# A change to a kernel

A Trainium2 kernel in Tile. Each change is traced through the code before it is run; then its result is given, and at the end why.

## The inputs

The reference program's inputs, by name, type and shape:

~~~text
L0_attn_u: float32 [8, 512, 256]
L0_attn_in_proj_w: float32 [1552, 256]
L0_attn_conv_w: float32 [1024, 1, 4]
L0_attn_conv_b: float32 [1024]
L0_attn_dt_bias: float32 [8]
L0_attn_A_log: float32 [8]
L0_attn_D: float32 [8]
L0_attn_fc_D_w: float32 [8, 512]
L0_attn_norm_w: float32 [512]
L0_attn_out_proj_w: float32 [256, 512]
L0_ffn_Wr: float32 [256, 8]
L0_ffn_br: float32 [8]
L0_ffn_W1: float32 [8, 256, 1024]
L0_ffn_b1: float32 [8, 1024]
L0_ffn_W2: float32 [8, 1024, 256]
L0_ffn_b2: float32 [8, 256]
L1_attn_Wq: float32 [256, 256]
L1_attn_Wk: float32 [256, 256]
L1_attn_Wv: float32 [256, 256]
L1_attn_Wo: float32 [256, 256]
L1_attn_W_down_kv: float32 [256, 64]
L1_attn_W_up_k: float32 [64, 256]
L1_attn_W_up_v: float32 [64, 256]
L1_ffn_router_w: float32 [8, 256]
L1_ffn_router_b: float32 [8]
L1_ffn_experts_inter: float32 [7, 256, 1024]
L1_ffn_experts_out: float32 [7, 1024, 256]
~~~

## The kernel

This version passes the check below. Parts that the changes do not touch are left out, as marked.

~~~python
import itertools
from contextlib import ExitStack
import concourse.bass as bass
import concourse.tile as tile
from concourse import mybir
from concourse._compat import with_exitstack
from concourse.masks import make_identity
FP = mybir.dt.float32
I32 = mybir.dt.int32
AF = mybir.ActivationFunctionType
ALU = mybir.AluOpType
AX = mybir.AxisListType
PSUM = bass.MemoryType.PSUM
DRAM = bass.MemoryType.DRAM
P = 128
B, S, DM = 8, 512, 256
NT = B * S
NTILE = NT // P
TPB = S // P
KC = DM // P
EPS = 1e-5
DI, NH, HD, DS = 512, 8, 64, 128
# ... lines 23 to 25 left out
NE, FF = 8, 1024
FC = FF // P
NBLK = (NT + NE * (P - 1)) // P
CAP = NT // NE
NE1 = NE - 1
NSLOT1 = NE1 * CAP
HALF = CAP // 2
DW = DM + 2 * NE
AH, AD, DL = 16, 16, 64
VW = AH * (AD + 1) + 16
# ... lines 36 to 43 left out
def tile_kernel(ctx: ExitStack, tc: tile.TileContext, t, out: bass.AP):
    nc = tc.nc
    V, A, G, T, Y = nc.vector, nc.scalar, nc.gpsimd, nc.tensor, nc.sync
    const = ctx.enter_context(tc.tile_pool(name="const", bufs=1))
    dram = ctx.enter_context(tc.tile_pool(name="dram", bufs=1, space=DRAM))
    def ctile(name, shape, dtype=FP, pool=None):
        return (pool or const).tile(shape, dtype, name=name, tag=name)
    def load(name, shape, pool=None):
        w = ctile("w_" + name, shape, pool=pool)
        Y.dma_start(out=w, in_=t[name])
        return w
    ident = ctile("ident", [P, P])
    make_identity(nc, ident)
    ones = ctile("ones", [P, P])
    G.memset(ones, 1.0)
    def triangle(name, op, cm, step):
        m = ctile(name, [P, P])
        G.affine_select(out=m, in_=ones, pattern=[[step, P]], compare_op=op, fill=0.0, base=0, channel_multiplier=cm)
# ... lines 62 to 66 left out
    pidx = ctile("pidx", [P, 1])
    G.iota(pidx, pattern=[[0, 1]], base=0, channel_multiplier=1, allow_small_or_imprecise_dtypes=True)
    iota_e = ctile("iota_e", [P, NE])
    G.iota(iota_e, pattern=[[1, NE]], base=-NE, channel_multiplier=0, allow_small_or_imprecise_dtypes=True)
    iota_t = ctile("iota_t", [P, NTILE])
    G.iota(iota_t, pattern=[[P, NTILE]], base=0, channel_multiplier=0, allow_small_or_imprecise_dtypes=True)
    zero = ctile("zero", [P, DW])
    G.memset(zero, 0.0)
    xd0 = dram.tile([NBLK * P, DM], FP, name="xd0", tag="xd0")
    yd0 = dram.tile([NBLK * P, DM], FP, name="yd0", tag="yd0")
    xd1 = dram.tile([NSLOT1, DW], FP, name="xd1", tag="xd1")
    x1 = dram.tile([NT + P, DM], FP, name="x1", tag="x1")
    xtd = dram.tile([B, P, KC, S], FP, name="xtd", tag="xtd")
    exd = dram.tile([4, P, P], FP, name="exd", tag="exd")
    EDGE = P // NH
    fdd = dram.tile([B, NH, S], FP, name="fdd", tag="fdd")
    xn1 = dram.tile([NT, DM], FP, name="xn1", tag="xn1")
    xtd1 = dram.tile([B, P, KC, S], FP, name="xtd1", tag="xtd1")
    def rows_of(src, b):
        return src[b * S : (b + 1) * S, :].rearrange("(c p) d -> p c d", p=P)
    def clear(dst, rows, lo, hi):
        n = rows // P
# ... lines 89 to 92 left out
    def norm_and_project(x_of, xn, xT_of, w_proj, n_proj, proj, pool, bank):
        for b in range(B):
# ... lines 95 to 107 left out
            xT = xT_of(b)
            for k in range(KC):
# ... lines 110 to 112 left out
                A.copy(xT[:, k, :], tp)
            pp = bank("pp", [P, TPB, n_proj], 1)
            for c in range(TPB):
                for k in range(KC):
                    T.matmul(
                        pp[:, c, :], xT[:, k, c * P : (c + 1) * P], w_proj[:, k, :],
# ... lines 119 to 159 left out
    def ranks(pool, bank, mask, hold):
        flat = mask.rearrange("p t e -> p (t e)")
        both = bank("both", [P, 2, NTILE * NE], 1)
        T.matmul(both[:, 0, :], row_lt, flat, start=True, stop=True)
        T.matmul(both[:, 1, :], ones, flat, start=True, stop=True)
# ... lines 165 to 169 left out
        while sh < NTILE:
# ... lines 171 to 174 left out
            sh *= 2
        rank = pool.tile(E3, FP, name="rk_r", tag="rk_r")
        V.tensor_tensor(rank, cum, total, ALU.subtract)
        V.tensor_tensor(rank, rank, pre, ALU.add)
        n = pool.tile([P, NE], FP, name="rk_n", tag="rk_n")
        V.tensor_copy(n, cum[:, NTILE - 1, :])
        return rank, n
    def slots_of(pool, oh, where, tag):
        pick = pool.tile(E3, FP, name="so_p", tag="so_p")
        V.tensor_tensor(pick, oh, where, ALU.mult)
# ... lines 185 to 220 stand in the diff
    m2 = l0.enter_context(tc.tile_pool(name="m2", bufs=2))
    mp = l0.enter_context(tc.tile_pool(name="mp", bufs=1, space=PSUM))
    xs = ctx.enter_context(ExitStack())
    xn = xs.enter_context(tc.tile_pool(name="x0", bufs=1, side="right")).tile(
        [P, NTILE, DM], FP, name="xn0", tag="xn0"
    )
    r0 = ExitStack()
    r0p = r0.enter_context(tc.tile_pool(name="r0", bufs=2))
    r0b = r0.enter_context(tc.tile_pool(name="r0b", bufs=1))
    us = {}
    def ask(b):
        us[b] = m1.tile([P, TPB, DM], FP, name="u", tag="u", bufs=2)
        Y.dma_start(out=us[b], in_=rows_of(t["u"], b))
    ask(0)
    w_small = load("w_small", [P, KC, 2 * NH + NE], l0c)
    ask(1)
    dt_bias = load("dt_bias", [P, 2 * NH], l0c)
    a_log = load("a_log", [P, 2 * NH], l0c)
    br = load("br", [P, NE], l0c)
    conv_w = load("conv_w", [P, NXBC, 4], l0c)
    conv_b = load("conv_b", [P, NXBC], l0c)
    d_rep = load("d_rep", [P, HC], l0c)
    d_col = load("d_col", [NH, 1], l0c)
    fcd = load("fcd", [P, HC, 32], l0c)
    norm_w = load("norm_w", [P, HC], l0c)
    w_in = ctile("w_in", [P, KC, 2 * P * HC + NXBC * P - DI], pool=l0c)
    w_out = ctile("w_out", [P, HC, DM], pool=l0c)
    V.tensor_scalar(conv_w, conv_w, 0.5, None, ALU.mult)
    V.tensor_scalar(conv_b, conv_b, 0.5, None, ALU.mult)
    share = ctile("share", [P, 1], pool=l0c)
    G.memset(share, 1.0 / (32 * DI))
    LOW, MSK = (row_gt, row_lt), (row_le, row_ge)
    TRI = [l0c.tile([P, HP2], FP, name=f"half{d}", tag=f"half{d}") for d in range(2)]
    for d in range(2):
        for q in range(2):
            r = slice(q * HP2, (q + 1) * HP2)
            G.tensor_copy(TRI[d][r, :], MSK[d][r, r])
    pick = ctile("pick", [P, NH], pool=l0c)
# ... lines 259 to 265 left out
    gate = ctile("gate", [P, NTILE])
    slot0 = ctile("slot0", [P, NTILE], I32)
# ... lines 268 to 271 left out
    def bank(name, shape, tag="gen"):
        return mp.tile(shape, FP, name=name, tag=("e", "s")[tag] if isinstance(tag, int) else tag, bufs=2)
    def row(name):
        return m2.tile([P, S], FP, name=name, tag="row", bufs=8)
    proj = r0b.tile([P, NTILE, 2 * NH + NE], FP, name="proj0", tag="proj0")
    def steps():
        pool, big = r0p, r0b
        xTs = {}
        def keep(b):
            Y.dma_start(out=xtd[b], in_=xTs[b])
        def x_of(b):
# ... lines 283 to 286 left out
            n = NBLK // B + 1
            clear(xd0, NBLK * P, b * n, min(NBLK, (b + 1) * n))
            if b == 3:
                Y.dma_start(out=w_in, in_=t["w_in"])
            if b == 5:
                Y.dma_start(out=w_out, in_=t["w_out"])
            return us[b]
        def xT_of(b):
            xTs[b] = m2.tile([P, KC, S], FP, name="xT", tag="xT")
            return xTs[b]
        norm_and_project(x_of, xn, xT_of, w_small, 2 * NH + NE, proj, pool, bank)
        keep(B - 1)
# ... lines 299 to 301 left out
        A.activation(u, u, AF.Exp, scale=-1.0)
# ... lines 303 to 317 left out
        for d in range(2):
            of = slice(d * NH, (d + 1) * NH)
            V.tensor_tensor(da[:, d], dt[:, :, of], bc(ea[:, of], 1, [P, NTILE, NH]), ALU.mult)
    def route0():
        big = r0b
        _, pr = softmax_experts(big, proj[:, :, 2 * NH :], br)
# ... lines 324 to 349 left out
        G.iota(iota_b, pattern=[[1, NBLK]], base=0, channel_multiplier=0, allow_small_or_imprecise_dtypes=True)
# ... lines 351 to 358 left out
        for i in range(NTILE):
            one = G.indirect_dma_start(
# ... lines 361 to 363 left out
            for other in sent:
                tc.declare_no_dep(one.ins, other.ins, reason="rows go to slots of their own")
            sent.append(one)
            if i % 2:
                yield
    def decays():
# ... lines 370 to 377 left out
        for d in range(2):
            r = slice(d * HP2, (d + 1) * HP2)
# ... lines 380 to 384 left out
    def edges():
# ... lines 386 to 394 left out
        Y.dma_start(out=exd.rearrange("g p l -> p g l"), in_=e8)
    steps()
    l1c = tl = w_r = rb = w_q = w_o = w_uk = w_uv = w_kv = band = slot1 = iota_n = proj1 = vt0 = qk0 = r1b = noop = None
# ... lines 398 to 400 left out
    with ExitStack() as es:
        p1, p2, psum = m1, m2, mp
# ... lines 403 to 407 left out
        def fetch(j, *names):
            if j < NBLK:
                for name in names:
                    n, bufs = {"xd": (DM, 3), "w1": (KC * FF, 2), "w2": (FC * DM, 2), "b12": (FC + DM, 2)}[name]
                    w = held[name, j] = e2.tile([P, n], FP, name=name, tag=name, bufs=bufs)
                    if name == "xd":
                        Y.dma_start(out=w, in_=xd0[j * P : (j + 1) * P, :])
                    else:
                        G.indirect_dma_start(
# ... lines 417 to 420 left out
        def blocks():
            nonlocal e2
            r0.close()
            xs.close()
            e2 = es.enter_context(tc.tile_pool(name="e2", bufs=2, side="right"))
            def turned(j):
                xd = held.pop(("xd", j))
# ... lines 428 to 431 left out
                A.copy(xdT, tp)
# ... lines 433 to 439 left out
            for j in range(NBLK):
                xdT, (w1, w2, b12) = nxt, (held.pop((name, j)) for name in ("w1", "w2", "b12"))
                hT = [e2.tile([P, FC // 2, P], FP, name="hT", tag="hT", bufs=2) for _ in range(2)]
                for half in range(2):
                    hp = bank("h_ps", [P, FC // 2, P], "e")
                    for i in range(FC // 2):
                        f = half * FC // 2 + i
# ... lines 447 to 451 left out
                    for i in range(FC // 2):
                        f = half * FC // 2 + i
# ... lines 454 to 464 left out
                for f in range(FC):
                    T.matmul(
                        yp, hT[f // 4][:, f % 4, :], w2[:, f * DM : (f + 1) * DM], start=(f == 0), stop=(f == FC - 1)
# ... lines 468 to 472 left out
                V.tensor_tensor(yo, yp, b12[:, FC:], ALU.add)
                Y.dma_start(out=yd0[j * P : (j + 1) * P, :], in_=yo)
# ... lines 475 to 477 left out
        def late():
            asked = {}
            def ask(b, c):
                if c == 0:
                    x = tl.tile([P, TPB, DM], FP, name="xr", tag="xr", bufs=2)
                    Y.dma_start(out=x, in_=rows_of(x1, b))
                    asked[b] = (x, [])
                yg = tl.tile([P, DM], FP, name="yg", tag="yg", bufs=8)
                asked[b][1].append(yg)
                G.indirect_dma_start(
# ... lines 488 to 491 left out
            yield from second_weights()
            shape = [P, TPB]
            for b in range(B):
                while batch_done <= b:
                    yield
                if b not in asked:
                    for c in range(TPB):
                        ask(b, c)
                        if b < B - 1 or c == TPB - 1:
                            yield
                x, yg = asked[b]
                def ahead(c):
                    if (b + 1 in asked) if c else (b + 1 < B and batch_done > b + 1):
                        ask(b + 1, c)
                mv = tl.tile([P, TPB, 2], FP, name="mv1", tag="mv1", bufs=2)
                for c in range(TPB):
                    i = b * TPB + c
                    V.scalar_tensor_tensor(x[:, c, :], yg[c], gate[:, i : i + 1], x[:, c, :], ALU.mult, ALU.add)
                    st = tl.tile([P, 6], FP, name="st1", tag="st1", bufs=4)
                    V.bn_stats(st, x[:, c, :])
                    V.bn_aggr(mv[:, c, :], st)
                    if c == 1:
                        ahead(0)
                        yield
                ve = tl.tile(shape, FP, name="ve1", tag="ve1")
                V.tensor_scalar(ve, mv[:, :, 1], EPS, None, ALU.add)
                ahead(1)
                yield
                Y.dma_start(out=rows_of(x1, b), in_=x)
                sq = root(tl, ve, shape)
                ahead(2)
                yield
                rs = newton(tl, ve, sq, shape)
                xn = tl.tile([P, TPB, DM], FP, name="xn", tag="xn")
                for c in range(TPB):
                    V.tensor_scalar(xn[:, c, :], x[:, c, :], mv[:, c, 0:1], rs[:, c : c + 1], ALU.subtract, ALU.mult)
                ahead(3)
                yield
                Y.dma_start(out=rows_of(xn1, b), in_=xn)
                xT = tl.tile([P, KC, S], FP, name="xT1", tag="xT1")
                for k in range(KC):
                    tp = late_bank("tp1", [P, S])
                    for c in range(TPB):
                        T.transpose(tp[:, c * P : (c + 1) * P], xn[:, c, k * P : (k + 1) * P], ident)
                    A.copy(xT[:, k, :], tp)
                    yield
                Y.dma_start(out=xtd1[b], in_=xT)
                pp = late_bank("pp1", [P, TPB, NE])
                for c in range(TPB):
                    for k in range(KC):
                        T.matmul(
                            pp[:, c, :], xT[:, k, c * P : (c + 1) * P], w_r[:, k, :],
                            start=(k == 0), stop=(k == KC - 1),
                        )
# ... lines 546 to 553 stand in the diff
                    )
        def second_weights():
            nonlocal l1c, tl, w_r, rb, w_q, w_o, w_uk, w_uv, w_kv, band, slot1, iota_n, proj1, vt0, qk0
            es.close()
            l1c = ctx.enter_context(tc.tile_pool(name="l1c", bufs=1, side="right"))
            tl = tls.enter_context(tc.tile_pool(name="tl", bufs=1, side="right"))
            w_r = load("w_r", [P, KC, NE], l1c)
# ... lines 561 to 577 stand in the diff
                band, pattern=[[1, NBAND]], base=P - S, channel_multiplier=-1, allow_small_or_imprecise_dtypes=True
            )
            w_kv = ctile("w_kv", [P, KC, DL], pool=l1c)
            both = tl.tile([P, 2, KC, DM], FP, name="w_kt", tag="xr", bufs=2)
            Y.dma_start(out=both[:, 0], in_=t["w_kt"])
            Y.dma_start(out=both[:, 1], in_=t["w_vt"])
            w_dn = ctile("w_dn", [P, KC, DL], pool=tl)
            Y.dma_start(out=w_dn, in_=t["w_dn"])
            yield
            A.activation(band, band, AF.Abs)
            A.activation(band, band, AF.Exp, scale=-DECAY)
            V.tensor_tensor(both[:, 0], both[:, 0], both[:, 1], ALU.add)
            yield
            wp = bank("wp", [P, KC, DL], "e")
# ... lines 592 to 597 left out
            V.tensor_copy(w_kv, wp)
            yield
        def chain(parts):
            def piece():
                part, *args = parts.pop(0)
# ... lines 603 to 605 left out
        class Batch:
            def __init__(self, b):
                self.b = b
            def load(self):
                self.xT = p2.tile([P, KC, S], FP, name="xT", tag="xT")
                Y.dma_start(out=self.xT, in_=xtd[self.b])
            def project(self, o):
                pj = bank("pj", [P, S])
                for k in range(KC):
                    T.matmul(
                        pj, w_in[:, k, o * P : (o + 1) * P], self.xT[:, k, :], start=(k == 0), stop=(k == KC - 1)
                    )
                return pj
            def conv(self, q, out_):
                pj = self.project(HC + q)
# ... lines 621 to 631 left out
            def x_part(self, q):
                if q == 0:
                    self.x = p1.tile([P, HC, S], FP, name="x", tag="x")
                return self.conv(q, self.x[:, q, :])
            def bc_part(self, q):
                if q == 0:
                    self.bc = p2.tile([P, NXBC - HC, S], FP, name="bc", tag="bc")
                return self.conv(HC + q, self.bc[:, q, :])
            def skip(self):
# ... lines 641 to 644 left out
                A.copy(four, fp)
                def rest():
# ... lines 647 to 650 left out
                    Y.dma_start(out=fdd[self.b], in_=fd[:NH, :])
                return rest
            def ask(self, k):
                if k == 0:
                    self.fr = {}
                self.fr[k] = p2.tile([P, S], FP, name="fr", tag="fr")
                for i in range(2):
                    Y.dma_start(
                        out=self.fr[k][HD * i : HD * (i + 1), :], in_=bc(fdd[self.b, 2 * k + i, :], 0, [HD, S])
                    )
            def start(self):
                self.yT = p2.tile([P, HC, S], FP, name="yT", tag="yT")
# ... lines 663 to 666 left out
                def second(k):
                    y, x = self.yT[:, k, :], self.x[:, k, :]
                    for to, of in ((slice(1, S), slice(0, S - 1)), (slice(0, S - 1), slice(1, S))):
                        V.scalar_tensor_tensor(y[:, to], x[:, of], d_rep[:, k : k + 1], y[:, to], ALU.mult, ALU.add)
                return chain([(p, k) for k in range(HC) for p in (first, second)])
            def tokens(self, c):
                if c == 0:
                    self.xdt, self.b_tok = {}, {}
                i, cols = self.b * TPB + c, slice(c * P, (c + 1) * P)
# ... lines 676 to 679 left out
                A.copy(xt, xp)
                for d in range(2):
                    xdt = self.xdt[c, d] = p2.tile([P, DI], FP, name="xdt", tag="xdt", bufs=8)
                    G.tensor_tensor(heads(xdt), heads(xt), bc(dt[:, i, d * NH : (d + 1) * NH], 2, HP), ALU.mult)
                def b_part():
# ... lines 685 to 688 left out
                    bt = self.b_tok[c] = p2.tile([P, 2, P], FP, name="b_tok", tag="b_tok", bufs=5)
                    A.copy(bt[:, need[0] : need[-1] + 1, :], bp[:, need[0] : need[-1] + 1, :])
                return b_part
            def z_part(self, o):
                if o == 0:
                    self.z = p1.tile([P, HC, S], FP, name="z", tag="z")
                pj = self.project(o)
# ... lines 696 to 698 left out
            def gate(self):
                self.u = p1.tile([P, TPB, DM], FP, name="u", tag="u", bufs=2)
                Y.dma_start(out=self.u, in_=rows_of(t["u"], self.b))
# ... lines 702 to 706 left out
            def squares(self):
                ps = bank("ss", [P, S])
                for k in range(HC):
                    T.matmul(ps[32 * k : 32 * k + 32, :], ones[:, :32], self.z[:, k, :], start=True, stop=True)
                self.ss = row("ssr")
                A.copy(self.ss, ps)
            def scale(self):
                ps = bank("sm", [P, TPB])
                for c in range(TPB):
                    T.matmul(ps[:, c : c + 1], self.ss[:, c * P : (c + 1) * P], share, start=True, stop=True)
                shape = [P, TPB]
                ms = p2.tile(shape, FP, name="ms", tag="ms")
                def mean():
                    V.tensor_scalar(ms, ps, EPS, None, ALU.add)
                    return square_root
                def square_root():
                    sq = root(p2, ms, shape)
                    def rest():
                        self.rs = newton(p2, ms, sq, shape)
                    return rest
                return mean
            def output(self, c):
# ... lines 729 to 733 left out
                def add():
                    x = self.u[:, c, :]
                    V.scalar_tensor_tensor(x, op, self.rs[:, c : c + 1], x, ALU.mult, ALU.add)
                    if c == TPB - 1:
                        Y.dma_start(out=rows_of(x1, self.b), in_=self.u)
                return add
        class Chunk:
            def __init__(self, n):
# ... lines 742 to 744 left out
                self.cols = slice(self.c * P, (self.c + 1) * P)
                self.first, self.last = self.step == 0, self.step == TPB - 1
            def prepare(self):
                d = self.d
                self.au = p1.tile(HH, FP, name="au", tag="au")
                G.tensor_tensor(self.au, bc(da[:, d, self.i, :], 2, HH), bc(TRI[d], 1, HH), ALU.mult)
                if not self.first:
                    self.ex = p2.tile([P, HC, P], FP, name="ex", tag="ex", bufs=3)
                    at = self.i % EDGE * NH
                    for i in range(2):
                        Y.dma_start(
# ... lines 756 to 758 left out
            def segments(self):
                seg = psum.tile([P, 2, NH, HP2], FP, name="seg", tag="seg", bufs=1)
                for q in range(2):
                    r = slice(q * HP2, (q + 1) * HP2)
# ... lines 763 to 766 left out
                self.mt = p2.tile(H3, FP, name="mt", tag="mt")
# ... lines 768 to 831 left out
        N = len(chunk)
        pending = []
        def slot(work=None):
# ... lines 835 to 862 left out
        with tc.manual_schedule(engines=ENGINES):
            def others(n):
                b, j = n // 8, n % 8
                now, past, next_ = batch[b], batch.get(b - 1), batch.get(b + 1)
                work = []
# ... lines 868 to 881 left out
                elif j == 5:
                    put(next_, "bc_part", 1), put(now, "z_part", 0), put(now, "z_part", 1)
                elif j == 6:
                    put(next_, "bc_part", 2), put(next_, "bc_part", 3), put(now, "z_part", 2)
                else:
                    if b + 2 < B:
                        batch[b + 2].load()
                    put(next_, "tokens", 0), put(next_, "tokens", 3), put(now, "z_part", 3)
                return work
            rows, rest = itertools.chain(route0(), blocks()), late()
            def fill(n):
                for _ in range(n):
                    if next(rows, "end") == "end":
                        next(rest, None)
            for n in range(N):
                batch_done = n // 8 - (n % 8 < 5)
                work = others(n)
                now = chunk[n]
# ... lines 900 to 902 left out
                ahead = chunk[n + 1] if n + 1 < N else None
                def turn():
                    slot(work.pop(0) if work else None)
                if ahead:
                    ahead.segments()
# ... lines 908 to 910 left out
                if n % 8 == 5 and next_:
                    pending.append(beginning)
                fill(1)
                if ahead:
                    ahead.cross(range(NH // 2))
                now.inside()
                if ahead:
                    ahead.cross(range(NH // 2, NH))
                turn()
                fill(1)
                now.before()
                if ahead:
                    ahead.pairs(batch[ahead.b])
                fill(1)
                turn()
                now.behind()
                if ahead:
                    ahead.weigh()
                fill(1)
                while work:
# ... lines 931 to 937 left out
                if n % 8 == 3 and n // 8 < NE1:
# ... lines 939 to 942 left out
            last = batch[B - 1]
            pending.append(last.gate())
            while pending:
# ... lines 946 to 955 left out
            batch_done = B
# ... lines 957 to 960 left out
    with tc.tile_pool(name="a1", bufs=1) as p1, tc.tile_pool(name="a2", bufs=2) as p2, tc.tile_pool(
        name="ap", bufs=1, space=PSUM
    ) as psum, ExitStack() as es:
        def bank(name, shape):
            return psum.tile(shape, FP, name=name, tag="bank", bufs=1)
        late_bank = bank
        r1s = ExitStack()
        def route1():
            nonlocal r1b, noop
            tls.close()
            big = r1b = r1s.enter_context(tc.tile_pool(name="r1b", bufs=1, side="right"))
# ... lines 972 to 991 left out
            rank, _ = ranks(
# ... lines 993 to 995 left out
            V.tensor_tensor(noop, pr[:, :, NE1], mask[:, :, NE1], ALU.mult)
# ... lines 997 to 999 left out
            G.memset(valid[:, :, NE1 : NE1 + 1], 0.0)
# ... lines 1001 to 1009 left out
        def expert_rows(e, half):
            at = slice(e * CAP + half * HALF, e * CAP + (half + 1) * HALF)
            xd = e2.tile([P, 2, DW], FP, name="e_xd", tag="e_rows")
            Y.dma_start(out=xd, in_=xd1[at, :].rearrange("(c p) d -> p c d", p=P))
            return xd
        def expert_w1(e):
            w1 = e1.tile([P, KC, FF], FP, name="e_w1", tag="e_w1")
            Y.dma_start(out=w1, in_=t["ei"][e])
            return w1
        def experts():
            w1, xd = expert_w1(0), expert_rows(0, 0)
            yield
            for e in range(NE1):
                w2 = e1.tile([P, FC, DM], FP, name="e_w2", tag="e_w2")
                Y.dma_start(out=w2, in_=t["eo"][e])
                for half in range(2):
# ... lines 1026 to 1030 left out
                    A.copy(xdT, tp)
# ... lines 1032 to 1037 left out
                    to = e2.tile([P, 2], I32, name="e_to", tag="e_to")
                    V.tensor_copy(to, none)
                    yield
                    hT = e1.tile([P, FC, HALF], FP, name="e_hT", tag="e_hT")
                    for f in range(FC):
# ... lines 1043 to 1051 left out
                    elif e + 1 < NE1:
                        w1, xd = expert_w1(e + 1), expert_rows(e + 1, 0)
                    yo = e2.tile([P, 2, DM], FP, name="e_yo", tag="e_yo")
                    for c in range(2):
                        yp = bank("e_yp", [P, DM])
                        for f in range(FC):
                            T.matmul(
                                yp, hT[:, f, c * P : (c + 1) * P], w2[:, f, :], start=(f == 0), stop=(f == FC - 1)
                            )
                            if f % 2 == 1 and f < FC - 1:
                                yield True
                        A.mul(yo[:, c, :], yp, share[:, c : c + 1])
                        G.indirect_dma_start(
                            out=x1, out_offset=bass.IndirectOffsetOnAxis(ap=to[:, c : c + 1], axis=0),
                            in_=yo[:, c, :], in_offset=None, bounds_check=NT + P - 1, oob_is_err=True,
                            compute_op=ALU.add,
                        )
                        yield
        def spread(rows, got, n, by=None):
            for g in range(4):
# ... lines 1072 to 1095 stand in the diff
                b, c = i // TPB, i % TPB
                if c == 0 and b + 2 < B:
                    ask_rows(b + 2)
                if c == 0:
                    V.tensor_copy(to_send[b][:, :, DM : DM + NE], to_send["shares"][:, i : i + TPB, :])
                    V.tensor_copy(to_send[b][:, :, DM + NE :], bc(iota_n[:, i : i + TPB], 2, [P, TPB, NE]))
                x = to_send[b][:, c, :]
                at = turn(r1b, i)
                for k in range(2):
                    one = G.indirect_dma_start(
                        out=xd1, out_offset=bass.IndirectOffsetOnAxis(ap=at[:, k : k + 1], axis=0),
                        in_=x, in_offset=None, bounds_check=NSLOT1 - 1, oob_is_err=False,
                    )
                    for other in sent:
                        tc.declare_no_dep(one.ins, other.ins, reason="rows go to slots of their own")
                    sent.append(one)
# ... lines 1112 to 1114 left out
        def ask_rows(b):
            to_send[b] = r1b.tile([P, TPB, DW], FP, name="xs", tag="xs", bufs=B)
            Y.dma_start(out=to_send[b][:, :, :DM], in_=rows_of(xn1, b))
        def turn(pool, i):
            at = pool.tile([P, 2], I32, name="at", tag="at", bufs=6)
            V.tensor_copy(at, slot1[:, i, :])
            return at
        class Ending:
            def __init__(self, b, c, op, held):
                self.i, self.c, self.op, (self.oT, self.os) = b * TPB + c, c, op, held
                self.at = slice(c * P, (c + 1) * P)
            def out(self):
                self.last = p2.tile([P, P], FP, name="osq", tag="osq")
                A.copy(self.last, self.op[:, self.at])
            def divide(self):
# ... lines 1130 to 1133 left out
                sm = p2.tile([P, 8], FP, name="smq", tag="smq")
                V.reciprocal(sm, tq[:, :, AD])
                self.oq = p2.tile([P, 8, AD], FP, name="oq", tag="oq")
                V.tensor_tensor(self.oq, tq[:, :, :AD], bc(sm, 2, [P, 8, AD]), ALU.mult)
            def back(self):
                tp = psum.tile([P, P], FP, name="tb", tag="s_ps", bufs=4)
                T.transpose(tp, self.oq.rearrange("p h d -> p (h d)"), ident)
                A.copy(self.oT[:, 1, self.at], tp)
            def project(self):
                fp = psum.tile([P, DM], FP, name="finq", tag="s_ps", bufs=4)
                for j in range(KC):
                    T.matmul(fp, self.oT[:, j, self.at], w_o[:, j, :], start=(j == 0), stop=(j == KC - 1))
                V.tensor_tensor(x_sb[:, self.i, :], x_sb[:, self.i, :], fp, ALU.add)
                Y.dma_start(out=out[self.i * P : (self.i + 1) * P, :], in_=x_sb[:, self.i, :])
        def finish(b, oT):
            for c in range(TPB):
# ... lines 1150 to 1152 left out
                fo = p2.tile([P, DM], FP, name="fo", tag="fo")
                A.copy(fo, fp)
# ... lines 1155 to 1160 left out
        def send(b):
            G.dma_start(out=rows_of(out, b), in_=x_sb[:, b * TPB : (b + 1) * TPB, :])
        def combine():
            for b in range(B):
                G.dma_start(out=x_sb[:, b * TPB : (b + 1) * TPB, :], in_=rows_of(x1, b), accum_op=ALU.add)
# ... lines 1166 to 1169 left out
        class Step:
            def __init__(self, b, g, c, inputs):
                self.b, self.g, self.c = b, g, c
                self.q, self.k, self.v = inputs["q"][g], inputs["k"][g], inputs["v"]
            def scores(self):
                cols = slice(self.c * P, (self.c + 1) * P)
                at = S - P - self.c * P
                sp = [psum.tile([P, S], FP, name="s_ps", tag="s_ps", bufs=4) for _ in range(4)]
                for i in range(4):
                    r = slice(32 * i, 32 * i + AD)
                    T.matmul(sp[i], self.q[r, cols], self.k[r, :], start=True, stop=True)
                self.p = [p2.tile([P, S], FP, name="s1", tag="s1", bufs=12) for _ in range(4)]
                mx = p2.tile([P, 4], FP, name="mx", tag="mx", bufs=4)
                self.ng = p2.tile([P, 4], FP, name="ng", tag="ng", bufs=4)
                for i in range(4):
                    V.tensor_scalar(self.p[i], sp[i], -CLAMP, CLAMP, ALU.max, ALU.min)
                for i in range(4):
                    V.tensor_tensor_reduce(
                        out=self.p[i], in0=self.p[i], in1=band[:, at : at + S], scale=1.0,
                        scalar=-3.0e38, op0=ALU.mult, op1=ALU.max, accum_out=mx[:, i : i + 1],
                    )
                V.tensor_scalar(self.ng, mx, -1.0, None, ALU.mult)
            def exps(self, heads):
                for i in heads:
                    A.activation(self.p[i], self.p[i], AF.Exp, bias=self.ng[:, i : i + 1])
            def transpose(self, pT, heads):
                cc = self.c % 2
                for i in heads:
                    pp = psum.tile([P, TPB, P], FP, name="p_ps", tag="p_ps", bufs=2)
                    for k in range(TPB):
                        T.transpose(pp[:, k, :], self.p[i][:, k * P : (k + 1) * P], ident)
                    A.copy(pT[i][:, :, cc * P : (cc + 1) * P], pp)
            def values(self, pT, op):
                half = self.c // 2
                for k in range(TPB):
                    for i in range(4):
                        h = 4 * self.g + i
                        T.matmul(
                            op[32 * i : 32 * i + 32, half * 2 * P : (half + 1) * 2 * P],
                            self.v[:, k, h * (AD + 1) : h * (AD + 1) + 32], pT[i][:, k, :],
                            start=(k == 0), stop=(k == TPB - 1),
                        )
        def divide(b, g, op, od, rd, held):
            os = p1.tile([P, S], FP, name="os", tag="row", bufs=2)
            A.copy(os, op)
            if b == B - 1 and g == 2:
                held.append(os)
                return
            Y.dma_start(out=od[g].rearrange("i r s -> (i r) s"), in_=os)
# ... lines 1219 to 1222 left out
            if j == 0:
                held.append(p1.tile([P, KC, S], FP, name="oT", tag="oT"))
            oT = held[0]
            sm = p2.tile([P, 32], FP, name="sm", tag="sm")
            for gg in range(2):
                Y.dma_start(out=oT[64 * gg : 64 * gg + 64, j, :], in_=od[2 * j + gg, :, :AD, :])
                Y.dma_start(
                    out=sm[64 * gg : 64 * gg + 64, :],
                    in_=od[2 * j + gg, :, AD, :].rearrange("i (p f) -> i p f", f=32),
                )
            yield
            V.reciprocal(sm, sm)
            Y.dma_start(out=rd[8 * j : 8 * j + 8, :].rearrange("h (p f) -> (h p) f", f=32), in_=sm)
            rb = p1.tile([P, S], FP, name="rb", tag="row", bufs=2)
            Y.dma_start(out=rb, in_=bc(rd[8 * j : 8 * j + 8, :], 1, [8, AD, S]))
            yield
            yield
            V.tensor_tensor(oT[:, j, :], oT[:, j, :], rb, ALU.mult)
# ... lines 1241 to 1257 stand in the diff
                for _ in range(k):
# ... lines 1259 to 1266 stand in the diff
                            half_done.clear()
                        return True
                    except StopIteration:
# ... lines 1270 to 1276 stand in the diff
                if late_left:
                    last_rows(LATE[n])
                    return
                if next(routing, "end") != "end":
                    return
                for _ in range(2):
                    if next(sends, "end") == "end" and ready is None:
                        ready = n
                        r1s.close()
                        e1 = es.enter_context(tc.tile_pool(name="f1", bufs=1, side="right"))
                        e2 = es.enter_context(tc.tile_pool(name="f2", bufs=2, side="right"))
                        work = experts()
                        next(work)
            steps = [(b, g, c) for b in range(B) for g in range(4) for c in range(TPB)]
            N = len(steps)
# ... lines 1292 to 1316 stand in the diff
                for chain in list(chains):
                    if next(chain, "end") == "end":
                        chains.remove(chain)
                if ready is not None and n == ready + 3:
                    idle.append(work)
                begun = n >= 1
                if begun:
                    fill()
                if 1 <= n <= N:
                    done[n - 1].exps((0, 1))
                m = n - 2
                if m >= 0 and m % 2 == 0 and m >= 2:
# ... lines 1329 to 1334 left out
                    elif s.c == TPB - 1:
                        chains.append(divide(s.b, s.g, s_op, *s.scratch))
                        next(chains[-1], None)
                    if begun:
                        fill()
                if 0 <= m < N:
                    if m % 2 == 0:
                        s_pT = [p2.tile([P, TPB, 2 * P], FP, name="pT", tag="pT", bufs=5) for _ in range(4)]
# ... lines 1343 to 1362 left out
            for _ in rows:
# ... lines 1364 to 1366 left out
            for one in tails[:2]:
                one.project()
            for part in ("divide", "back", "project"):
                for one in tails[2:]:
                    getattr(one, part)()
            while fill() or chains:
                for chain in list(chains):
                    if next(chain, "end") == "end":
                        chains.remove(chain)
            for _ in rows:
                pass
def layout(i):
    import numpy as np
    def rows(w):
        return w.reshape(-1, P, w.shape[-1]).transpose(1, 0, 2)
    def cols(v):
        return v.reshape(-1, P).T
# ... lines 1384 to 1387 left out
    a = {
        "u": i["L0_attn_u"].reshape(NT, DM),
        "w_in": rows(w_in[:, :n_in]),
        "w_small": rows(np.concatenate([w_in[:, n_in:], i["L0_ffn_Wr"]], axis=1)),
        "w_out": rows(i["L0_attn_out_proj_w"].T),
        "norm_w": cols(i["L0_attn_norm_w"]),
        "conv_w": rows(i["L0_attn_conv_w"].reshape(-1, 4)),
        "conv_b": cols(i["L0_attn_conv_b"]),
        "d_rep": cols(np.repeat(i["L0_attn_D"], HD)),
        "d_col": i["L0_attn_D"].reshape(NH, 1),
        "fcd": rows(np.pad(i["L0_attn_fc_D_w"].T, ((0, 0), (0, 32 - NH)))),
# ... lines 1399 to 1401 left out
        "w1": i["L0_ffn_W1"].reshape(NE, KC, P, FF).transpose(0, 2, 1, 3).reshape(NE * P, KC * FF),
        "w2": i["L0_ffn_W2"].reshape(NE, FC, P, DM).transpose(0, 2, 1, 3).reshape(NE * P, FC * DM),
        "b12": np.concatenate([
            i["L0_ffn_b1"].reshape(NE, FC, P).transpose(0, 2, 1).reshape(NE * P, FC), np.repeat(i["L0_ffn_b2"], P, 0),
        ], axis=1),
        "w_r": rows(i["L1_ffn_router_w"].T),
        "rb": every(i["L1_ffn_router_b"]),
        "w_q": rows(i["L1_attn_Wq"]),
        "w_kt": rows(i["L1_attn_Wk"].T),
        "w_vt": rows(i["L1_attn_Wv"].T),
# ... lines 1412 to 1418 stand in the diff
    return {k: np.ascontiguousarray(v) for k, v in a.items()}
def build(arrays):
    import concourse.bacc as bacc
    nc = bacc.Bacc("TRN2", target_bir_lowering=False, num_devices=1)
    t = {
        k: nc.dram_tensor(f"in_{k}_dram", v.shape, mybir.dt.from_np(v.dtype), kind="ExternalInput").ap()
        for k, v in arrays.items()
    }
    out = nc.dram_tensor("out_0_dram", (NT, DM), FP, kind="ExternalOutput").ap()
    with tile.TileContext(nc) as tc:
        tile_kernel(tc, t, out)
    return nc
def kernel(**inputs):
    import numpy as np
    from concourse.bass_utils import run_bass_kernel_spmd
    arrays = layout({k: np.asarray(v) for k, v in inputs.items()})
    nc = build(arrays)
    r = run_bass_kernel_spmd(nc, [{f"in_{k}_dram": v for k, v in arrays.items()}], core_ids=[0])
    return r.results[0]["out_0_dram"].reshape(B, S, DM)
~~~

## The check

Each version is built for the chip and then run in the instruction-level simulator with its race detector on. The run must end, and the outputs must be finite and agree with the reference within bounds. A version can fail by a data race, a semaphore race, a deadlock, NaN or inf, wrong values, a read of memory that it has not written, or a refusal by the build. The simulator fills memory that was never written with NaN and refuses most reads of bytes that still belong to an earlier tile. Tile gives a tile its slot at its first write; tiles of one tag take their slots in the order in which the code first writes them, while other ready work may be reordered; a deadlock over slots is found when the kernel is built.

## Change 1, to the kernel above

~~~diff
--- before.py
+++ after.py
@@ -185,36 +185,48 @@
         s = pool.tile([P, NTILE], FP, name="so_s" + tag, tag="so_s" + tag)
         V.tensor_reduce(s, pick, AX.X, ALU.add)
         return s
-    def project(xT, lat, flat, vt, rows, bank, spread=None):
-        lp = bank("lp", [DL, S])
+    HS = S // 2
+    SIDES = [(i, slice(i * DL, (i + 1) * DL)) for i in range(2)]
+    def project(xT, lat, flat, vt, rows, bank):
+        lp = bank("lp", [P, HS])
         for k in range(KC):
-            T.matmul(lp, w_kv[:, k, :], xT[:, k, :], start=(k == 0), stop=(k == KC - 1))
-        A.copy(lat[:DL, :], lp)
+            for i, r in SIDES:
+                T.matmul(
+                    lp[r, :], w_kv[:, k, :], xT[:, k, i * HS : (i + 1) * HS], start=(k == 0), stop=(k == KC - 1)
+                )
+        A.copy(lat, lp)
         yield
-        for n in ("q", "k"):
-            fl = flat(n)
+        fl = flat("q")
+        for o in range(KC):
+            ps = bank("qp", [P, S])
+            for k in range(KC):
+                T.matmul(ps, w_q[:, k, o * P : (o + 1) * P], xT[:, k, :], start=(k == 0), stop=(k == KC - 1))
+            A.mul(fl[:, o, :], ps, 1.0 / 16.0)
+            yield
+        Y.dma_start(out=rows["q"].rearrange("(o p) s -> p o s", p=P), in_=fl)
+        fl = flat("k")
+        for i, r in SIDES:
+            ps = bank("kp", [P, KC, HS])
             for o in range(KC):
-                ps = bank(n + "p", [P, S])
-                if n == "q":
-                    for k in range(KC):
-                        T.matmul(
-                            ps, w_q[:, k, o * P : (o + 1) * P], xT[:, k, :], start=(k == 0), stop=(k == KC - 1)
-                        )
-                    A.mul(fl[:, o, :], ps, 1.0 / 16.0)
-                else:
-                    T.matmul(ps, w_uk[:, o * P : (o + 1) * P], lat[:DL, :], start=True, stop=True)
-                    A.copy(fl[:, o, :], ps)
-                yield
-            Y.dma_start(out=rows[n].rearrange("(o p) s -> p o s", p=P), in_=fl)
-            if spread:
-                spread(n)
-        for c in range(TPB):
-            vp = bank("vp", [P, VW])
-            T.matmul(vp, lat[:, c * P : (c + 1) * P], w_uv, start=True, stop=True)
-            A.copy(vt[:, c, :], vp)
-            yield
+                T.matmul(ps[:, o, :], w_uk[r, o * P : (o + 1) * P], lat[r, :], start=True, stop=True)
+            A.copy(fl[:, :, i * HS : (i + 1) * HS], ps)
+            yield
+        Y.dma_start(out=rows["k"].rearrange("(o p) s -> p o s", p=P), in_=fl)
+        for i, r in SIDES:
+            vp = bank("vp", [P, 2, AH * AD])
+            for c in range(2):
+                T.matmul(vp[:, c, :], lat[r, c * P : (c + 1) * P], w_uv[r, :], start=True, stop=True)
+            A.copy(
+                vt[:, 2 * i : 2 * i + 2, : AH * (AD + 1)].rearrange("p t (h e) -> p t h e", e=AD + 1)[:, :, :, :AD],
+                vp.rearrange("p t (h e) -> p t h e", e=AD),
+            )
+            yield
+    def with_ones(vt):
+        G.memset(vt[:, :, : AH * (AD + 1)].rearrange("p t (h e) -> p t h e", e=AD + 1)[:, :, :, AD:], 1.0)
+        G.memset(vt[:, :, AH * (AD + 1) :], 0.0)
+        return vt
     def rows_qk():
-        return {n: dram.tile([DM, S], FP, name=n + "d", tag=n + "d", bufs=2) for n in ("q", "k")}
+        return {n: dram.tile([DM, S], FP, name=n + "d", tag=n + "d", bufs=B) for n in ("q", "k")}
     l0 = ctx.enter_context(ExitStack())
     l0c = l0.enter_context(tc.tile_pool(name="l0c", bufs=1))
     m1 = l0.enter_context(tc.tile_pool(name="m1", bufs=1))
@@ -546,8 +558,7 @@
                 yield
                 V.tensor_copy(proj1[:, b * TPB : (b + 1) * TPB, :], pp)
                 if b == 0:
-                    lat = tl.tile([DL + 1, S], FP, name="lat", tag="lat")
-                    G.memset(lat[DL : DL + 1, :], 1.0)
+                    lat = tl.tile([P, HS], FP, name="lat", tag="lat")
                     yield from project(
                         xT, lat, lambda n: tl.tile([P, KC, S], FP, name=n + "c", tag="xn"), vt0, qk0,
                         lambda name, shape: bank(name, shape, "e"),
@@ -561,17 +572,16 @@
             rb = load("rb", [P, NE], l1c)
             w_q = load("w_q", [P, KC, DM], l1c)
             w_o = load("w_o", [P, KC, DM], l1c)
-            w_uk = load("w_uk", [DL, DM], l1c)
-            w_uv = ctile("w_uv", [DL + 1, VW], pool=l1c)
-            G.memset(w_uv, 0.0)
-            hv = w_uv[:, : AH * (AD + 1)].rearrange("p (h e) -> p h e", e=AD + 1)
-            Y.dma_start(out=hv[:DL, :, :AD], in_=t["w_uv"])
-            G.memset(hv[DL : DL + 1, :, AD : AD + 1], 1.0)
+            w_uk = ctile("w_uk", [P, DM], pool=l1c)
+            w_uv = ctile("w_uv", [P, AH * AD], pool=l1c)
+            for _, r in SIDES:
+                Y.dma_start(out=w_uk[r, :], in_=t["w_uk"])
+                Y.dma_start(out=w_uv[r, :], in_=t["w_uv"])
             slot1 = ctile("slot1", [P, NTILE, 2], I32, l1c)
             iota_n = ctile("iota_n", [P, NTILE], pool=l1c)
             G.iota(iota_n, pattern=[[P, NTILE]], base=-NT, channel_multiplier=1, allow_small_or_imprecise_dtypes=True)
             proj1 = ctile("proj1", [P, NTILE, NE], pool=l1c)
-            vt0 = ctile("vt0", [P, TPB, VW], pool=l1c)
+            vt0 = with_ones(ctile("vt0", [P, TPB, VW], pool=l1c))
             qk0 = rows_qk()
             band = ctile("band", [P, NBAND], pool=l1c)
             G.iota(
@@ -1072,24 +1082,45 @@
                 wide = p2.tile([P, S], FP, name=n + "T", tag=n + "T", bufs=6)
                 for i in range(4):
                     h = 4 * g + i
-                    to, of = wide[32 * i : 32 * i + AD, :], rows[n][h * AD : (h + 1) * AD, :]
+                    to, of = wide[32 * i : 32 * i + AD, :], rows[h * AD : (h + 1) * AD, :]
                     if by:
                         by.dma_start(out=to, in_=of)
                     else:
                         loads.append((to, of))
-                got[n].append(wide)
+                got.append(wide)
         loads = []
         def load_some(k):
             for to, of in loads[:k]:
                 Y.dma_start(out=to, in_=of)
             del loads[:k]
-        def inputs_of(b, xT, got):
-            rows = rows_qk()
-            got["v"] = p2.tile([P, TPB, VW], FP, name="vt", tag="vt")
-            yield from project(
-                xT, lat, lambda n: p1.tile([P, KC, S], FP, name=n + "c", tag="qkc"), got["v"], rows, bank,
-                lambda n: spread(rows, got, n),
-            )
+        kept = {}
+        def inputs():
+            xT = {}
+            def ask_xT(b):
+                if b < B:
+                    xT[b] = p2.tile([P, KC, S], FP, name="xT", tag="xT")
+                    Y.dma_start(out=xT[b], in_=xtd1[b])
+            ask_xT(1)
+            for b in range(1, B):
+                if b + 1 < B - 1:
+                    ask_xT(b + 1)
+                elif b == B - 1:
+                    ask_xT(b)
+                    yield
+                rows = rows_qk()
+                yield from project(
+                    xT.pop(b), lat, lambda n: p1.tile([P, KC, S], FP, name=n + "c", tag="qkc"), vt1, rows, bank
+                )
+                vd = dram.tile([P, TPB, VW], FP, name="vd", tag="vd", bufs=B)
+                Y.dma_start(out=vd, in_=vt1)
+                kept[b] = (rows, vd)
+        def inputs_of(b):
+            rows, vd = kept.pop(b)
+            got = {"q": [], "k": [], "v": p2.tile([P, TPB, VW], FP, name="vt", tag="vt")}
+            Y.dma_start(out=got["v"], in_=vd)
+            for n in ("q", "k"):
+                spread(rows[n], got[n], n)
+            return got
         def send_rows():
             sent = []
             for i in range(NTILE):
@@ -1241,17 +1272,23 @@
             yield
             if g == 3:
                 urgent.insert(0, finish(b, oT))
-        lat = p1.tile([DL + 1, S], FP, name="lat", tag="lat")
-        G.memset(lat[DL : DL + 1, :], 1.0)
+        lat = p1.tile([P, HS], FP, name="lat", tag="lat")
+        vt1 = with_ones(p1.tile([P, TPB, VW], FP, name="vt1", tag="vt1"))
         with tc.manual_schedule(engines=ENGINES):
             got = {"q": [], "k": [], "v": vt0}
-            spread(qk0, got, "q", Y)
-            spread(qk0, got, "k", A)
+            spread(qk0["q"], got["q"], "q", Y)
+            spread(qk0["k"], got["k"], "k", A)
             finished, combined = set(), set()
-            urgent, idle, chains = [], [], []
+            urgent, ahead, idle, chains = [], [inputs()], [], []
+            WORK = NE1 * 2 * (1 + FC + 2 * FC // 2)
+            LAST = 118
+            spent = 0
+            def due():
+                return WORK * (n - ready - 2) / (LAST - ready - 2)
             rows, routing, sends, work, ready, e1 = combine(), route1(), send_rows(), None, None, None
             LATE = (2, 2, 2, 2, 2)
             half_done = []
+            early = 0
             late_left = True
             def last_rows(k):
                 nonlocal late_left
@@ -1259,8 +1296,11 @@
                     if next(rest, "end") == "end":
                         late_left = False
             def fill():
-                while queue := half_done or urgent or idle:
+                nonlocal spent, early
+                while queue := half_done or urgent or (early and ahead) or (idle if idle and spent < due() else []):
                     try:
+                        early -= queue is ahead
+                        spent += queue[0] is work
                         if next(queue[0]):
                             half_done[:] = queue[:1]
                         else:
@@ -1270,7 +1310,7 @@
                         queue.pop(0)
                 return False
             def more():
-                if ready is not None and n > ready + 3:
+                if spent == WORK:
                     next(rows, None)
             def follow():
                 nonlocal work, ready, e1, e2
@@ -1292,25 +1332,22 @@
             last_rows(1)
             done = []
             tails = []
-            inputs = {0: got}
             for n in range(N + 3):
                 if n < N:
                     b, g, c = steps[n]
-                    if (g, c) == (0, 3) and b + 1 < B:
-                        xT = p2.tile([P, KC, S], FP, name="xT", tag="xT")
-                        Y.dma_start(out=xT, in_=xtd1[b + 1])
-                    if (g, c) == (1, 2) and b + 1 < B:
-                        inputs[b + 1] = {"q": [], "k": []}
-                        urgent.append(inputs_of(b + 1, xT, inputs[b + 1]))
+                    if (g, c) == (2, 0) and b + 1 < B:
+                        got = inputs_of(b + 1)
                     if (g, c) == (0, 0):
+                        now_in = got
                         od = dram.tile([4, 4, 32, S], FP, name="od", tag="od", bufs=2)
                         rd = dram.tile([AH, S], FP, name="rd", tag="rd", bufs=2)
                         scratch = (od, rd, [])
-                    now = Step(b, g, c, inputs[b])
+                    now = Step(b, g, c, now_in)
                     now.scratch = scratch
                     done.append(now)
                     now.scores()
                 load_some(6)
+                early = 2
                 if n == N + 1:
                     for one in tails:
                         one.back()
@@ -1412,7 +1449,7 @@
         "w_o": rows(i["L1_attn_Wo"]),
         "w_dn": rows(i["L1_attn_W_down_kv"]),
         "w_uk": i["L1_attn_W_up_k"],
-        "w_uv": i["L1_attn_W_up_v"].reshape(DL, AH, AD),
+        "w_uv": i["L1_attn_W_up_v"].reshape(DL, AH * AD),
         "ei": i["L1_ffn_experts_inter"].reshape(NE1, KC, P, FF).transpose(0, 2, 1, 3),
         "eo": i["L1_ffn_experts_out"].reshape(NE1, FC, P, DM).transpose(0, 2, 1, 3),
     }
~~~

### Trace

1. The hunks in order.
- `project`: `lp` becomes [128, 256], one sequence half per 64 partitions; `lat` is [128, 256]; `kp` is [128, 2, 256] and `vp` [128, 2, 256]; `with_ones` is new; DRAM tags `qd`, `kd` get `bufs=B`.
- `late`: `lat` reshaped, its memset removed.
- `second_weights`: `w_uk`, `w_uv` are loaded twice, into partitions 0-63 and 64-127; `vt0` passes through `with_ones`.
- `spread` takes one tensor and one list; new generator `inputs()` projects batches 1-7 through the single tile `vt1` into DRAM `vd` (`bufs=B`) and records `kept[b]`; `inputs_of(b)` pops `kept[b]`.
- Set-up: `lat`, `vt1`, `ahead`, `WORK`, `LAST`, `due()`, `early`.
- `fill` and `more`: new queue order; `combine` is stepped when `spent == WORK`.
- Main loop: `inputs_of(b + 1)` at (g, c) = (2, 0); `early = 2` on each step.
- `layout`: `w_uv` is [64, 256].

2. `lp`. The issue order is (k0, i0), (k0, i1), (k1, i0), (k1, i1), with `start=(k == 0)`. Does the second start clear the first group's bits? The Trainium skill, "PSUM — Partial Sum Buffer", says a first matmul clears the bank only on the 32-partition quadrants that it writes. `lp[0:64]` covers quadrants 0-1 and `lp[64:128]` quadrants 2-3, so both groups accumulate. Both contract over 128 partitions, so they are column tiles, not different row tiles. `A.copy(lat, lp)` reads 128 × 256 values, all written. Side i holds tokens 256·i to 256·i+255.

3. `kp` and `vp`. Side 1 uses `w_uk[64:128]` and `lat[64:128]`: both operands start at partition 64, a row tile other than side 0's. Can two row tiles write one bank at once? Each side calls `bank(...)` for a tile of its own, 2 × 256 × 4 = 2048 bytes, exactly one bank. With `bufs=1` in the second phase, side 1's tile takes the slot only after `A.copy` has read side 0's, and that copy waits for side 0's matmuls. Within a tile every matmul has `start=True, stop=True` on its own columns, so nothing accumulates and cleared bits do no harm. `fl[:, :, i*HS:(i+1)*HS]` over i = 0, 1 covers all 512 columns before the store.

4. `vt`. Side i, chunk c gives tokens 256·i + 128·c, stored at index 2i + c, which is the token tile. The copy writes columns h·17 to h·17+15; `with_ones` writes h·17+16 (1.0) and 272-287 (0.0). All 288 columns are written before `Y.dma_start(out=vd, in_=vt1)`. The old code made the same ones through the extra row of `lat`. `values` reads up to 15·17+32 = 287. `vt1` is one tile, and its rewrite for batch b+1 is a tracked write after the read by the `vd` store.

5. When is `kept[b]` set? `project` yields 1 + 2 + 2 + 2 = 7 times; `kept[b]` is set on the call after the last yield, so `kept[1]` at call 8, `kept[2]` at 15, `kept[6]` at 43, and with the extra yield `kept[7]` at 51. `early = 2` allows two calls a step, when `urgent` and `half_done` are empty. Two `fill()` sites are printed: one on every n ≥ 1, one on even m ≥ 2. `inputs_of(1)` runs at n = 8. The printed sites give 7 calls (n = 1-7) plus 2 (n = 4, 6), which is 9, at most 2 a step; `urgent` is empty until the first `finish`. 9 ≥ 8, so the pop finds its key. After that about 24 calls arrive per 16 steps against 7 needed plus `finish`.

6. Does `inputs` read `xtd1[b]` before `late` has traced its store? Reads come at call 1 (batches 1, 2), call 8 (3), 15 (4), 22 (5), 29 (6), 43 (7). At two calls a step these fall no earlier than n = 1, 4, 8, 11, 15, 22. `late_left` drains through `last_rows(1)` and `LATE`, five steps of two, indexed by n, so `late` ends by about n = 5; with 11 calls left it is inside batch 7, whose body has about nine yields plus the asks. Batches 1-6 are stored before the phase and batch 7 long before n = 22. The call of `follow` is in left-out lines.

7. Shared PSUM tag `bank` (`bufs=1`). `project` yields only after each tile's reader is issued. `late` holds `pp` across a `yield` before `V.tensor_copy(proj1..., pp)`, while `inputs` now allocates `bank` from n = 1. Can that deadlock? If a `project` tile falls between the write of `pp` and its copy, TensorE waits for the slot, and the slot needs the VectorE copy traced one step later, behind `scores` operations whose matmuls are traced before that step's first `fill()`. That is a wait and not a cycle, even under a manual schedule. Whether TensorE waits there depends on where the pause falls. `last_rows` takes pairs after one single call; the last pair must hold the call that ends the generator. If the final two calls are "matmuls, yield" and "copy, end", both fall in one pair: `LATE` has five entries and `LATE[5]` would fail, so the end comes by call 11; with the end at call 11, calls 10 and 11 form the pair at n = 4. The exact count rests on left-out lines, and an end at call 10 would split them.

8. Experts. Per half, by the printed yields: one yield, the `f` loop (taken as 8, its yields left out), then 2 × (3 + 1) = 8; 17 × 14 = 238. `WORK` = 7·2·(1 + 8 + `2*8//2` = 8) = 238, which agrees. The first `next(work)` is outside `fill`, so counted call 238 ends at the last yield, after the last scatter into `x1` is traced. `more` then steps `combine`. Call 239 raises `StopIteration` with `spent` 239; it needs 238 < `due()`, that is n > 118, after which `more` stops. The remaining rows are taken by `for _ in rows`. `due()` is reached only with `idle` non-empty, so `ready` is set. `half_done` comes first in the queue, so an open `e_yp` group is finished before `project` takes the bank. In the final `while fill()`, n = 130 gives `due()` above 238, so it drains.

9. SBUF tags. `xT` has 2 slots: the load for b+1 waits for batch b−1's readers, all traced earlier. `vt` has 2 slots: at n = 16b+8 the slot of batch b−1 is long released. `qT`, `kT` (6 slots) are allocated at n = 16b+8 and written through `loads`, 6 a step: q tiles g0-g3 first. Live then are g2, g3 of batch b plus four new, 6 in all; g0 and g1 were last read by n = 16b+7. All 32 loads are issued in six steps, before n = 16b+16. DRAM tags hold 8 tiles for 8 and 7 uses. Growth is `vt1`, 4608 bytes, less 1 KiB each from `lat`; the total cannot be formed.

10. Forecast. No printed line gives a certain fault. The open risk is the left-out lines that finish batches after `combine`. The riskiest new access is the row tile at partition 64 writing PSUM, closed by `ps = bank("kp", [P, KC, HS])` inside the side loop. The version is expected to pass.

Verdict before the run: it passes the check (chance of passing: 66 in 100).

### Result

The version passed the check. It also gave the right result on a Trainium2 chip.

## Why change 1 passed

A near version failed with a data race:

~~~text
PsumBankConflict: PSUM bank conflict (core 0): PE WRITE(kp_7719) and the earlier PE WRITE(kp_7719) both use PSUM bank 1, partitions 0-31, and nothing orders them: the earlier instruction is PE instruction #2535 and engine PE is only synchronized with PE instructions through #2519. PSUM collision: two Tensor Engine matmuls from different row tiles (stationary operands at SBUF partitions 0 and 64, tiling mode 64x128) write the same PSUM bank quadrant (partitions 0-127 and 0-127) without ordering. The PE array runs different row tiles of one tiling mode concurrently; on trn2 this is NRT error 1004 (PSUM_COLLISION) at 4 or more fp32 columns per matmul and silently wrong sums at 1-2 columns.
[cut]
~~~

From that version to this one:

~~~diff
--- before.py
+++ after.py
@@ -197,29 +197,26 @@
         A.copy(lat, lp)
         yield
-        for n in ("q", "k"):
-            fl = flat(n)
+        fl = flat("q")
+        for o in range(KC):
+            ps = bank("qp", [P, S])
+            for k in range(KC):
+                T.matmul(ps, w_q[:, k, o * P : (o + 1) * P], xT[:, k, :], start=(k == 0), stop=(k == KC - 1))
+            A.mul(fl[:, o, :], ps, 1.0 / 16.0)
+            yield
+        Y.dma_start(out=rows["q"].rearrange("(o p) s -> p o s", p=P), in_=fl)
+        fl = flat("k")
+        for i, r in SIDES:
+            ps = bank("kp", [P, KC, HS])
             for o in range(KC):
-                ps = bank(n + "p", [P, S])
-                if n == "q":
-                    for k in range(KC):
-                        T.matmul(
-                            ps, w_q[:, k, o * P : (o + 1) * P], xT[:, k, :], start=(k == 0), stop=(k == KC - 1)
-                        )
-                    A.mul(fl[:, o, :], ps, 1.0 / 16.0)
-                else:
-                    for i, r in SIDES:
-                        T.matmul(
-                            ps[:, i * HS : (i + 1) * HS], w_uk[r, o * P : (o + 1) * P], lat[r, :],
-                            start=True, stop=True,
-                        )
-                    A.copy(fl[:, o, :], ps)
-                yield
-            Y.dma_start(out=rows[n].rearrange("(o p) s -> p o s", p=P), in_=fl)
-        for c in range(2):
+                T.matmul(ps[:, o, :], w_uk[r, o * P : (o + 1) * P], lat[r, :], start=True, stop=True)
+            A.copy(fl[:, :, i * HS : (i + 1) * HS], ps)
+            yield
+        Y.dma_start(out=rows["k"].rearrange("(o p) s -> p o s", p=P), in_=fl)
+        for i, r in SIDES:
             vp = bank("vp", [P, 2, AH * AD])
-            for i, r in SIDES:
-                T.matmul(vp[:, i, :], lat[r, c * P : (c + 1) * P], w_uv[r, :], start=True, stop=True)
+            for c in range(2):
+                T.matmul(vp[:, c, :], lat[r, c * P : (c + 1) * P], w_uv[r, :], start=True, stop=True)
             A.copy(
-                vt[:, c::2, : AH * (AD + 1)].rearrange("p t (h e) -> p t h e", e=AD + 1)[:, :, :, :AD],
+                vt[:, 2 * i : 2 * i + 2, : AH * (AD + 1)].rearrange("p t (h e) -> p t h e", e=AD + 1)[:, :, :, :AD],
                 vp.rearrange("p t (h e) -> p t h e", e=AD),
             )
~~~

The exposed place is the K and V up-projection in `project`. Side 0 takes `w_uk[r, ...]` and `lat[r, :]` from partition 0, side 1 from partition 64: two row tiles, each writing all 128 PSUM partitions.

The rule comes from the Trainium skill, "PSUM — Partial Sum Buffer": different row tiles may not write one bank at the same time and software must order them, while column tiles may share a bank. The message states the row-tile part of this rule.

The near version called `ps = bank(n + "p", [P, S])` once per `o` and ran `for i, r in SIDES` inside it, so both row tiles wrote one bank at disjoint columns. The message names that pair: two PE writes of `kp_7719`, bank 1, operands at partitions 0 and 64. Its `vp[:, i, :]` had the same form and would likely have collided next (not run).

Here `ps = bank("kp", [P, KC, HS])` and `vp = bank("vp", [P, 2, AH * AD])` stand inside the side loop. Each tile is 2 × 256 × 4 = 2048 bytes, one bank, written by one row tile. The sides get either two live tiles in different banks or one slot, handed over after `A.copy` has read side 0. `lp` shares a bank safely: its halves are column tiles on separate quadrants.

The trace in hindsight. Step 3 decided it: it asked whether two row tiles write one bank and closed on the per-side `bank(...)` call, the lines that differ from the near version. It argued only the `bufs=1` case; under tag "e" with `bufs=2`, separate live tiles give the protection.

One count is false and one is incomplete. Step 6 gives the batch body of `late` "about nine yields"; the printed body has seven (one at `c == 1`, one each after `ve`, `sq` and `xn`, two in the `k` loop, one after the `pp` matmuls), so 11 remaining calls could reach back into batch 6, whose `xtd1` read comes no earlier than n = 15. Step 9 says "less 1 KiB each from `lat`" as the only offset; `w_uv` also shrinks, from 288 to 256 columns, 128 bytes a partition.

Steps 5, 6, 7 and 8 rested on left-out lines (`fill` sites, `follow`, the yields in the `f` loop of `experts`). The build and the pass settle the slot wait of step 7, the `kept.pop` timing, the `xtd1` order, the `combine` order and the SBUF space.

To carry over. When a change makes matmul operands start at different SBUF partitions (0 and 64), check that no two row tiles of one tiling mode write the same PSUM bank quadrant without ordering, for example by giving each row tile a PSUM tile of its own; disjoint columns of one bank are not enough.
